# A change to a kernel

A Trainium2 kernel in raw Bass. Each change is traced through the code before it is run; then its result is given, and at the end why.

## The inputs

The reference program's inputs, by name, type and shape:

~~~text
L0_attn_hidden_states: float32 [4, 2048, 256]
L0_attn_in_proj_w: float32 [1024, 256]
L0_attn_conv_w: float32 [512, 4]
L0_attn_conv_b: float32 [512]
L0_attn_x_proj_w: float32 [96, 512]
L0_attn_dt_proj_w: float32 [512, 64]
L0_attn_dt_proj_b: float32 [512]
L0_attn_A_log: float32 [512, 16]
L0_attn_D_param: float32 [512]
L0_attn_out_proj_w: float32 [256, 512]
L0_ffn_w1_w: float32 [1024, 256]
L0_ffn_w1_s: float32 [1024]
L0_ffn_w2_w: float32 [1024, 256]
L0_ffn_w2_s: float32 [1024]
L0_ffn_h1_w: float32 [1024, 1024]
L0_ffn_h1_s: float32 [1024]
L0_ffn_h2_w: float32 [1024, 1024]
L0_ffn_h2_s: float32 [1024]
L0_ffn_w3_w: float32 [256, 1024]
L0_ffn_w3_s: float32 [256]
~~~

## The kernel

This version passes the check below. Parts that the changes do not touch are left out, as marked.

~~~python
import concourse.bass as bass
from concourse import mybir
from contextlib import ExitStack
import numpy as np
F32 = mybir.dt.float32
F32R = mybir.dt.float32r
I32 = mybir.dt.int32
ALU = mybir.AluOpType
ACT = mybir.ActivationFunctionType
P = 128
BATCH, SEQ, DM = 4, 2048, 256
DI, NS, DTR, TAPS = 512, 16, 64, 4
DH = 1024
NT = 512
TILES_B = SEQ // NT
TILES = BATCH * TILES_B
KM, KI, KH = DM // P, DI // P, DH // P
SUB = NT // P
GD = P // NS
NG = DI // GD
GC = P // GD
QUADS = NG // 4
HALF = P // 2
HRING = 8
EPS = 1e-5
EXP_LN = "natural_log_exp_and_others"
RSQRT_SEED = float(0x5F3759DF)
def group_place(g):
    chunk, k = divmod(g, GC)
    quadrant, step = k % 4, k // 4
    return chunk, quadrant, step
class Tile:
    def __init__(self, b, tt):
        self.b, self.tt = b, tt
    def count(self, per_tile, n):
        return self.b * (self.OF_STEP * per_tile) + (self.tt * per_tile + n)
    def following(self):
        if self.tt + 1 < self.OF_STEP:
            return type(self)(self.b, self.tt + 1)
        return type(self)(self.b + 1, 0)
class SeqTile(Tile):
    OF_STEP = TILES_B
class PairTile(Tile):
    OF_STEP = 2
OPENING = SeqTile(0, 0)
PAST = SeqTile(BATCH, 0)
def rstd_newton(dve, link, var4, y4, a4):
    link(dve.tensor_scalar(var4[:], var4[:], EPS, None, ALU.add))
    link(dve.tensor_scalar(a4[:].bitcast(I32), var4[:].bitcast(I32), 1, None, ALU.logical_shift_right))
    link(dve.tensor_scalar(y4[:].bitcast(I32), a4[:].bitcast(I32), -1.0, RSQRT_SEED, ALU.mult, ALU.add))
    for _ in range(4):
        link(dve.tensor_tensor(a4[:], y4[:], y4[:], ALU.mult))
        link(dve.tensor_tensor(a4[:], a4[:], var4[:], ALU.mult))
        link(dve.tensor_scalar(a4[:], a4[:], -0.5, 1.5, ALU.mult, ALU.add))
        link(dve.tensor_tensor(y4[:], y4[:], a4[:], ALU.mult))
def mamba_stage(nc, sems, xT, x, in_wT, conv_w, conv_b, xp_wT, dt_wT, dt_b, A_log, D_param, out_wT,
                pick, fold, ident, x1):
    ctx = ExitStack()
    with ctx:
        def sb(name, shape, dt=F32):
            return ctx.enter_context(nc.sbuf_tensor(name, shape, dt))
        def sem(name):
            return sems.enter_context(nc.semaphore(name))
        w_in = sb("w_in", [P, KM, 2 * DI])
        w_xp = sb("w_xp", [P, KI, DTR + 2 * NS])
        w_dt = sb("w_dt", [DTR, DI])
        w_out = sb("w_out", [P, KI, DM])
        w_conv = sb("w_conv", [P, KI, TAPS, P])
        pick_r = sb("pick_r", [P, HALF // GD, P], F32R)
# ... lines 70 to 72 left out
        cb = sb("cb", [P, KI])
# ... lines 74 to 77 left out
        xT_sb = sb("xT_sb", [P, KM, NT])
        x_nat = sb("x_nat", [P, SUB, DM])
        res = sb("res", [P, SUB, DM])
        xb = sb("xb", [P, KI, TAPS - 1 + NT])
        uz = [sb(f"uz{i}", [P, 2 * KI, NT]) for i in range(2)]
        d_parts = [sb(f"d_parts{i}", [P, 2, KI, NT], F32R) for i in range(2)]
        du_parts = [sb(f"du_parts{i}", [P, 2, KI, NT], F32R) for i in range(2)]
# ... lines 85 to 100 left out
        bank = [ctx.enter_context(nc.psum_tensor(f"bank{i}", [P, NT], F32)) for i in range(8)]
        p_mm, p_d, p_du, p_y = bank[0:2], bank[2:4], bank[4:6], bank[6:8]
# ... lines 103 to 107 left out
        x_mm, z_mm, conv_mm, xd_mm, rows_mm, dt_mm, out_mm = (
            sem(s) for s in ("x_mm", "z_mm", "conv_mm", "xd_mm", "rows_mm", "dt_mm", "out_mm"))
        x_sb, z_sb, conv_sb, xd_sb, rows_sb, dt_sb, out_sb = (
            sem(s) for s in ("x_sb", "z_sb", "conv_sb", "xd_sb", "rows_sb", "dt_sb", "out_sb"))
        halo, silu = sem("halo"), sem("silu")
# ... lines 113 to 115 left out
        d_bc, du_bc = sem("d_bc"), sem("du_bc")
        decay = sem("decay")
        dub = sem("dub")
        scanned = sem("scanned")
# ... lines 120 to 126 left out
        WEIGHTS = 12
        @block.sync
        def _(sp):
# ... lines 130 to 144 left out
            def load_xT(t):
                row = t.b if isinstance(t.b, int) else t.b % BATCH
                sp.dma_start(xT_sb[:], xT[row, :, t.tt * NT:(t.tt + 1) * NT]
                             .rearrange("(k p) t -> p k t", p=P)).then_inc(xT_in, 16)
            load_xT(OPENING)
            with sp.Fori(0, BATCH) as b:
                for tt in range(TILES_B):
                    t = SeqTile(b, tt)
                    nxt = t.following()
                    sp.wait_ge(z_mm, t.count(KI, KI))
                    sp.sem_inc(waited, 1)
                    load_xT(nxt)
                    sp.wait_ge(out_sb, t.count(SUB, 1))
                    sp.sem_inc(waited, 1)
                    sp.dma_start(x_nat[:], x[b, tt * NT:(tt + 1) * NT, :]
                                 .rearrange("(s p) c -> p s c", p=P)).then_inc(x_in, 16)
                    sp.wait_ge(ln_out, t.count(SUB, SUB))
                    sp.sem_inc(waited, 1)
                    sp.dma_start(x1[b, tt * NT:(tt + 1) * NT, :]
                                 .rearrange("(s p) c -> p s c", p=P), res[:]).then_inc(x1_out, 16)
            sp.wait_ge(x1_out, 16 * TILES + 16)
        @block.tensor
        def _(pe):
            pe.wait_ge(weights_in, 16 * WEIGHTS)
            pe.wait_ge(consts, 2)
            pe.sem_inc(folded, 2)
            def front(t, i):
                par = t.tt % 2
                if i < 4:
                    if i == 0:
                        pe.wait_ge(xT_in, t.count(16, 16))
                    if i < 2:
                        if t is not OPENING:
                            pe.wait_ge(out_sb, SeqTile(t.b, t.tt - 1).count(SUB, 1))
                    else:
                        pe.wait_ge(x_sb, t.count(KI, i - 1))
                    for k in range(KM):
                        last = pe.matmul(p_mm[i % 2][:], w_in[:, k, i * P:(i + 1) * P], xT_sb[:, k, :],
                                         start=k == 0, stop=k == KM - 1)
                    last.then_inc(x_mm, 1)
                elif i < 8:
                    j = i - 4
                    if j < 2:
                        pe.wait_ge(x_sb, t.count(KI, j + 3))
                    else:
                        pe.wait_ge(z_sb, t.count(KI, j - 1))
                    for k in range(KM):
                        last = pe.matmul(p_mm[j % 2][:], w_in[:, k, DI + j * P:DI + (j + 1) * P],
                                         xT_sb[:, k, :], start=k == 0, stop=k == KM - 1)
                    last.then_inc(z_mm, 1)
                elif i < 16:
                    j, half = divmod(i - 8, 2)
                    if half == 0:
                        if j < 2:
                            pe.wait_ge(z_sb, t.count(KI, j + 3))
                        else:
                            pe.wait_ge(conv_sb, t.count(KI, j - 1))
                        pe.wait_ge(x_sb, t.count(KI, KI))
                    for k in (2 * half, 2 * half + 1):
                        last = pe.matmul(p_mm[j % 2][:], w_conv[:, j, k, :], xb[:, j, k:k + NT],
                                         start=k == 0, stop=k == TAPS - 1)
                    if half:
                        last.then_inc(conv_mm, 1)
                elif i in (20, 21):
                    if i == 20:
                        pe.wait_ge(conv_sb, t.count(KI, KI - 1))
                        pe.wait_ge(silu, t.count(1, 1))
                    for k in (2 * (i - 20), 2 * (i - 20) + 1):
                        last = pe.matmul(p_mm[0][0:DTR + 2 * NS, :], w_xp[:, k, :], uz[par][:, k, :],
                                         start=k == 0, stop=k == KI - 1)
                    if i == 21:
                        last.then_inc(xd_mm, 1)
                elif i == 23:
                    pe.wait_ge(conv_sb, t.count(KI, KI))
                    pe.wait_ge(xd_sb, t.count(1, 1))
                    for m in range(2):
                        pe.matmul(p_mm[1 - m][:], spread_bc[DTR:DTR + 2 * NS, m, :],
                                  xd[DTR:DTR + 2 * NS, :], start=True, stop=True).then_inc(rows_mm, 1)
                elif i in (25, 30, 35, 40):
                    c = (i - 25) // 5
                    if c < 2:
                        pe.wait_ge(rows_sb, t.count(2, c + 1))
                    else:
                        pe.wait_ge(dt_sb, t.count(KI, c - 1))
                    pe.matmul(p_mm[1 - c % 2][:], w_dt[:, c * P:(c + 1) * P], xd[0:DTR, :],
                              start=True, stop=True).then_inc(dt_mm, 1)
            def spread(t, g):
                chunk, quadrant, step = group_place(g)
                par, half = t.tt % 2, quadrant // 2
                which = (quadrant % 2) * 4 + step
                pe.wait_ge(scanned, t.count(NG, g + 1))
                if quadrant % 4 == 0 and step == 0:
                    pe.wait_ge(d_lo, t.count(2 * KI, 2 * chunk + 2))
                    pe.wait_ge(du_lo, t.count(2 * KI, 2 * chunk + 2))
                pe.matmul(p_d[g % 2][:], pick_r[:, which, :], d_parts[par][:, half, chunk, :],
                          start=True, stop=True).then_inc(d_bc, 1)
                pe.matmul(p_du[g % 2][:], pick_r[:, which, :], du_parts[par][:, half, chunk, :],
                          start=True, stop=True).then_inc(du_bc, 1)
            def fold_quad(t, q):
                chunk, step = divmod(q, 4)
                if step == 0:
                    pe.wait_ge(y_sb, t.count(KI, chunk + 1))
                pe.wait_ge(hc_done, t.count(NG, 4 * q + 4 + HRING))
                for k in range(4):
                    last = pe.matmul(p_y[chunk % 2][32 * k:32 * k + 32, :], fold_w[:, step, :],
                                     hc[:, (4 * q + k) % HRING, :], start=step == 0, stop=step == 3,
                                     tile_position=(0, 32 * k))
                last.then_inc(folded, 1)
            def project(t, s):
                if s == 0:
                    pe.wait_ge(gated, t.count(KI, KI))
                if s < 2:
                    pe.wait_ge(dt_sb, t.following().count(KI, 3 + s))
                else:
                    pe.wait_ge(out_sb, t.count(SUB, s))
                zs = uz[t.tt % 2]
                for k in range(KI):
                    last = pe.matmul(p_mm[s % 2][:, 0:DM], zs[:, KI + k, s * P:(s + 1) * P],
                                     w_out[:, k, :], start=k == 0, stop=k == KI - 1)
                last.then_inc(out_mm, 1)
            for i in range(48):
                front(OPENING, i)
            for g in range(GC):
                spread(OPENING, g)
                if g % 4 == 3 and g > 3:
                    fold_quad(OPENING, g // 4 - 1)
            with pe.Fori(0, BATCH) as b:
                for tt in range(TILES_B):
                    t = SeqTile(b, tt)
                    nxt = t.following()
                    for i in range(NG):
                        now, g = (t, i + GC) if i < NG - GC else (nxt, i + GC - NG)
                        spread(now, g)
                        if i < 48:
                            front(nxt, i)
                        elif 56 <= i < 60:
                            project(t, i - 56)
                        if g % 4 == 3:
                            fold_quad(*((now, g // 4 - 1) if g > 3 else (t, QUADS - 1)))
            fold_quad(PAST, 3)
        @block.scalar
        def _(act):
# ... lines 287 to 290 left out
            act.wait_ge(zeroed, 1)
            act.activation(state[:], zeros[:], ACT.Copy).then_inc(saved, 16)
            def front(t, i):
                par = t.tt % 2
                if i == 0:
                    if t.tt == 0:
                        if t is not OPENING:
                            act.wait_ge(conv_mm, SeqTile(t.b, -1).count(KI, KI))
                        act.activation(xb[:, :, 0:TAPS - 1],
                                       zeros[:, 0:KI * (TAPS - 1)].rearrange("p (k w) -> p k w", k=KI),
                                       ACT.Copy).then_inc(halo, 1)
                    else:
                        act.wait_ge(conv_mm, SeqTile(t.b, t.tt - 1).count(KI, KI))
                        act.wait_ge(x_sb, SeqTile(t.b, t.tt - 1).count(KI, KI))
                        act.activation(xb[:, :, 0:TAPS - 1], xb[:, :, NT:NT + TAPS - 1],
                                       ACT.Copy).then_inc(halo, 1)
                elif i < 5:
                    j = i - 1
                    act.wait_ge(halo, t.count(1, 1))
                    act.wait_ge(x_mm, t.count(KI, j + 1))
                    act.activation(xb[:, j, TAPS - 1:], p_mm[j % 2][:], ACT.Copy).then_inc(x_sb, 1)
                elif i < 9:
                    j = i - 5
                    act.wait_ge(z_mm, t.count(KI, j + 1))
                    act.activation(uz[par][:, KI + j, :], p_mm[j % 2][:], ACT.Copy).then_inc(z_sb, 1)
                elif i in (10, 12, 14, 16):
                    j = (i - 10) // 2
                    act.wait_ge(conv_mm, t.count(KI, j + 1))
                    act.activation(uz[par][:, j, :], p_mm[j % 2][:], ACT.Identity,
                                   bias=cb[:, j:j + 1]).then_inc(conv_sb, 1)
                elif i == 18:
                    act.wait_ge(z_sb, t.count(KI, KI))
                    act.wait_ge(conv_sb, t.count(KI, KI))
                    act.activation(uz[par][:], uz[par][:], ACT.Silu).then_inc(silu, 1)
                    act.preload_act_table_set(EXP_LN)
                elif i == 22:
                    act.wait_ge(xd_mm, t.count(1, 1))
                    act.activation(xd[:], p_mm[0][0:DTR + 2 * NS, :], ACT.Copy).then_inc(xd_sb, 1)
                elif i == 24:
                    for m, rows in enumerate((b_rows, c_rows)):
                        act.wait_ge(rows_mm, t.count(2, m + 1))
                        act.activation(rows[par][:], p_mm[1 - m][:], ACT.Copy).then_inc(rows_sb, 1)
                for c in range(KI):
                    k, step = c % 2, i - 25 - 5 * c
                    n = t.count(4 * KI, 4 * c)
                    x_ps = p_mm[1 - c % 2]
                    if step == 1:
                        act.wait_ge(dt_mm, t.count(KI, c + 1))
                        if t is not OPENING or c > 1:
                            act.wait_ge(sp_dve, t.count(3 * KI, 3 * c - 3))
                            act.wait_ge(du_lo, t.count(2 * KI, 2 * c - 2))
                        act.activation(sp_e[k][:], x_ps[:], ACT.Abs, bias=dtb[:, c:c + 1]).then_inc(sp_act, 1)
                        act.wait_ge(sp_act, n + 1)
                        act.activation(sp_e[k][:], sp_e[k][:], ACT.Exp, scale=-1.0).then_inc(sp_act, 1)
                    elif step == 2:
                        act.wait_ge(sp_act, n + 2)
                        act.activation(sp_w[k][:], sp_e[k][:], ACT.Identity, bias=1.0).then_inc(sp_act, 1)
                        if t is not OPENING or c:
                            act.wait_ge(sp_dve, t.count(3 * KI, 3 * c))
                        act.activation(sp_l[:], sp_e[k][:], ACT.Ln, bias=1.0).then_inc(sp_act, 1)
                    elif step == 3:
                        act.activation(sp_r[k][:], x_ps[:], ACT.Relu, bias=dtb[:, c:c + 1]).then_inc(dt_sb, 1)
                    elif step == 6:
                        act.wait_ge(sp_dve, t.count(3 * KI, 3 * c + 3))
# ... lines 355 to 358 left out
            def split_high(parts, src, c, done):
                act.activation(parts[0:HALF, 0, c, :], src[0:HALF, :], ACT.Copy).then_inc(done, 1)
                act.activation(parts[HALF:P, 1, c, :], src[HALF:P, :], ACT.Copy).then_inc(done, 1)
            def scan_slot(t, g):
                act.wait_ge(d_bc, t.count(NG, g + 1))
                chunk, quadrant, step = group_place(g)
                act.activation(p_d[g % 2][:], p_d[g % 2][:], ACT.Exp,
                               scale=a_neg[:, g:g + 1]).then_inc(decay, 1)
            def save(t, q):
                act.wait_ge(scanned, t.count(NG, 4 * q + 4 + 2))
                slot = (4 * q) % HRING
                src = (zeros[:, 0:4] if t.tt == TILES_B - 1 else
                       h[:, slot:slot + 4, NT - 1:NT].rearrange("p a b -> p (a b)"))
                act.activation(state[:, 4 * q:4 * q + 4], src, ACT.Copy).then_inc(saved, 1)
            for i in range(49):
                front(OPENING, i)
            for g in range(GC):
                scan_slot(OPENING, g)
                if g % 4 == 2 and g > 3:
                    save(OPENING, g // 4 - 1)
            with act.Fori(0, BATCH) as b:
                for tt in range(TILES_B):
                    t = SeqTile(b, tt)
                    nxt = t.following()
                    for i in range(NG):
                        now, g = (t, i + GC) if i < NG - GC else (nxt, i + GC - NG)
                        scan_slot(now, g)
                        if g % 4 == 2:
# ... lines 387 to 389 left out
        def _(pool):
            pool.memset(zeros[:], 0.0).then_inc(zeroed, 1)
            pool.sem_inc(hc_done, HRING)
            def times_c(t, g):
                pool.wait_ge(scanned, t.count(NG, g + 1 + 2))
                if g == 0:
                    pool.wait_ge(rows_sb, t.count(2, 2))
                if g % 4 == 0:
                    pool.wait_ge(folded, t.count(QUADS, g // 4 + 1))
                s = g % HRING
                pool.tensor_tensor(hc[:, s, :], h[:, s, :], c_rows[t.tt % 2][:], ALU.mult).then_inc(hc_done, 1)
            def front(t, i):
                for c in range(KI):
                    if i == 25 + 5 * c + 6:
                        k = c % 2
                        pool.wait_ge(sp_dve, t.count(3 * KI, 3 * c + 3))
                        pool.wait_ge(silu, t.count(1, 1))
                        pool.tensor_tensor(sp_w[k][:], sp_r[k][:], uz[t.tt % 2][:, c, :],
                                           ALU.mult).then_inc(du, 1)
            def gate(t, c):
                pool.wait_ge(y_sb, t.count(KI, c + 1 + 2))
                zs = uz[t.tt % 2]
                pool.tensor_tensor(zs[:, KI + c, :], zs[:, c, :], zs[:, KI + c, :], ALU.mult).then_inc(gated, 1)
            for i in range(49):
                front(OPENING, i)
            for g in range(1, GC):
                times_c(OPENING, g - 1)
            with pool.Fori(0, BATCH) as b:
                for tt in range(TILES_B):
                    t = SeqTile(b, tt)
                    nxt = t.following()
                    for i in range(NG):
                        times_c(*((t, i + GC - 1) if i <= NG - GC else (nxt, i + GC - 1 - NG)))
                        front(nxt, i)
                        if i % GC == 6:
                            gate(t, i // GC)
            times_c(PAST, GC - 1)
        @block.vector
        def _(dve):
            dve.wait_ge(weights_in, 16 * WEIGHTS)
            ident_sb = uz[1][:, 2, 0:P]
            dve.tensor_copy(pick_r[:], uz[1][:, 0:2, :].rearrange("p a (g m) -> p (a g) m", m=P))
            dve.tensor_copy(spread_bc[:], uz[1][:, 2, P:3 * P].rearrange("p (a m) -> p a m", m=P))
            for j in range(KI):
                for k in range(TAPS):
                    last = dve.tensor_scalar(w_conv[:, j, k, :], ident_sb, taps[:, j, k:k + 1], None, ALU.mult)
            last.then_inc(consts, 1)
            dve.wait_ge(a_exp, 1)
            dve.tensor_scalar(a_neg[:], a_neg[:], -1.0, None, ALU.mult).then_inc(consts, 1)
            dve.sem_inc(scanned, 2)
            dve.sem_inc(y_sb, 2)
            dve.sem_inc(out_sb, 1)
            dve.sem_inc(x1_out, 16)
            def times_b(t, g):
                dve.wait_ge(du_bc, t.count(NG, g + 1))
                if g == 0:
                    dve.wait_ge(rows_sb, t.count(2, 2))
                dve.tensor_tensor(db[g % 2][:], p_du[g % 2][:], b_rows[t.tt % 2][:], ALU.mult).then_inc(dub, 1)
            def scan(t, g):
                dve.wait_ge(decay, t.count(NG, g + 1))
                dve.wait_ge(dub, t.count(NG, g + 1))
                if g % 4 == 0:
                    dve.wait_ge(saved, t.count(QUADS, g // 4 + QUADS - 1))
                dve.wait_ge(hc_done, t.count(NG, g + 1))
                dve.tensor_tensor_scan(h[:, g % HRING, :], p_d[g % 2][:], db[g % 2][:], state[:, g:g + 1],
                                       ALU.mult, ALU.add).then_inc(scanned, 1)
            def front(t, i):
                par = t.tt % 2
                for c in range(KI):
                    k, step = c % 2, i - 25 - 5 * c
                    n = t.count(3 * KI, 3 * c)
                    if step == 3:
                        dve.wait_ge(sp_act, t.count(4 * KI, 4 * c + 4))
                        dve.scalar_tensor_tensor(out=sp_w[k][:], in0=sp_w[k][:], scalar=-1.0, in1=sp_l[:],
                                                 op0=ALU.add, op1=ALU.subtract).then_inc(sp_dve, 1)
                    elif step == 4:
                        dve.wait_ge(sp_dve, n + 1)
                        dve.scalar_tensor_tensor(out=sp_e[k][:], in0=sp_w[k][:], scalar=0.0, in1=sp_e[k][:],
                                                 op0=ALU.max, op1=ALU.subtract).then_inc(sp_dve, 1)
                    elif step == 5:
                        dve.wait_ge(sp_dve, n + 2)
                        dve.wait_ge(dt_sb, t.count(KI, c + 1))
                        dve.tensor_tensor(sp_r[k][:], sp_r[k][:], sp_e[k][:], ALU.subtract).then_inc(sp_dve, 1)
                    elif step == 7:
                        dve.wait_ge(d_hi, t.count(2 * KI, 2 * c + 2))
                        split_low(d_parts[par], sp_r[k], c, d_lo)
                    elif step == 9:
                        dve.wait_ge(du_hi, t.count(2 * KI, 2 * c + 2))
                        split_low(du_parts[par], sp_w[k], c, du_lo)
            def split_low(parts, src, c, done):
                dve.tensor_tensor(parts[HALF:P, 0, c, :], src[0:HALF, :],
                                  parts[0:HALF, 0, c, :].bitcast(F32), ALU.subtract).then_inc(done, 1)
                dve.tensor_tensor(parts[0:HALF, 1, c, :], src[HALF:P, :],
                                  parts[HALF:P, 1, c, :].bitcast(F32), ALU.subtract).then_inc(done, 1)
            def skip(t, c):
                u = uz[t.tt % 2][:, c, :]
                dve.wait_ge(folded, t.count(QUADS, 4 * c + 4 + 2))
                dve.scalar_tensor_tensor(out=u, in0=u, scalar=dpar[:, c:c + 1], in1=p_y[c % 2][:],
                                         op0=ALU.mult, op1=ALU.add).then_inc(y_sb, 1)
            def residual(t, s):
                dve.wait_ge(out_mm, t.count(SUB, s + 1))
                if s == 0:
                    dve.wait_ge(x_in, t.count(16, 16))
                dve.tensor_tensor(res[:, s, :], p_mm[s % 2][:, 0:DM], x_nat[:, s, :], ALU.add).then_inc(out_sb, 1)
            N_LN = 1 + 3 + 16
            def norm(t):
                count = [0]
                def link(ins):
                    count[0] += 1
                    ins.then_inc(ln_dve, 1)
                    dve.wait_ge(ln_dve, t.count(SUB * 2 + N_LN, count[0]))
                dve.wait_ge(out_sb, t.count(SUB, SUB + 1))
                for s in range(SUB):
                    last = dve.bn_stats(stats[:, s, :], res[:, s, :])
                    last.then_inc(ln_dve, 1)
                dve.wait_ge(ln_dve, t.count(SUB * 2 + N_LN, SUB))
                dve.sem_inc(waited, 1)
                for s in range(SUB):
                    dve.bn_aggr(mv[:, s, :], stats[:, s, :]).then_inc(ln_dve, 1)
                count[0] = 2 * SUB
                dve.wait_ge(ln_dve, t.count(SUB * 2 + N_LN, 2 * SUB))
                link(dve.tensor_copy(var4[:], mv[:, :, 1:2].rearrange("p a b -> p (a b)")))
                rstd_newton(dve, link, var4, y4, a4)
                for s in range(SUB):
                    dve.tensor_scalar(res[:, s, :], res[:, s, :], mv[:, s, 0:1], y4[:, s:s + 1],
                                      ALU.subtract, ALU.mult).then_inc(ln_out, 1)
            for i in range(50):
                front(OPENING, i)
            for g in range(GC):
                times_b(OPENING, g)
                if g:
                    scan(OPENING, g - 1)
            with dve.Fori(0, BATCH) as b:
                for tt in range(TILES_B):
                    t = SeqTile(b, tt)
                    nxt = t.following()
                    for i in range(NG):
                        now, g = (t, i + GC) if i < NG - GC else (nxt, i + GC - NG)
                        times_b(now, g)
# ... lines 529 to 539 left out
W_COLS = (2 * KM + 2 * KH) * DH + KH * DM
W1_AT, W2_AT, H1_AT, H2_AT, W3_AT = 0, KM * DH, 2 * KM * DH, (2 * KM + KH) * DH, (2 * KM + 2 * KH) * DH
def ffn_stage(nc, sems, ctx, split, branch, weights, x1, scales, s3, ident, out):
    tag = "s_" if split else "g_"
    WT = F32R if split else F32
    parts = 2 if split else 1
    def sb(name, shape, dt=F32):
        return ctx.enter_context(nc.sbuf_tensor(tag + name, shape, dt))
    def sem(name):
        return sems.enter_context(nc.semaphore(tag + name))
# ... lines 550 to 561 left out
    bank = [ctx.enter_context(nc.psum_tensor(f"{tag}bank{i}", [P, NT], F32)) for i in range(8)]
# ... lines 563 to 572 left out
    STEPS = TILES // PairTile.OF_STEP
# ... lines 574 to 577 left out
    def _(sp):
        def body():
# ... lines 580 to 583 left out
            def load(t):
                row = t.b * (2 * NT) + t.tt * NT
                if t is not first:
                    row = row % (BATCH * SEQ)
                sp.dma_start(x_nat[t.tt][:], x1[bass.ds(row, NT), :].rearrange("(s p) c -> p s c", p=P))\
                  .then_inc(x_in[t.tt], 16)
            load(first)
            with sp.Fori(0, STEPS) as b:
                for tt in range(2):
                    t = PairTile(b, tt)
                    sp.wait_ge(summed, t.count(SUB, SUB))
                    sp.sem_inc(waited, 1)
                    load(t.following())
                    sp.wait_ge(ln_out, t.count(SUB, SUB))
                    sp.sem_inc(waited, 1)
                    sp.dma_start(out[bass.ds(b * (2 * NT) + tt * NT, NT), :]
                                 .rearrange("(s p) c -> p s c", p=P), res[:]).then_inc(stored, 16)
# ... lines 601 to 603 left out
    def _(pe):
        def body():
            pe.wait_ge(consts_in, 16 * 6)
            def product(dst, n_k, w_at, ins, rows_w, cols, wait=None):
                for k in range(n_k):
                    if wait:
                        wait(k)
                    for j in range(parts):
                        last = pe.matmul(dst, weights[:, w_at + k * rows_w + cols:w_at + k * rows_w + cols + P],
                                         ins[j][:, k, :], start=k == 0 and j == 0,
                                         stop=k == n_k - 1 and j == parts - 1)
                return last
            def transposes(t):
                pe.wait_ge(x_in[t.tt], t.b * 16 + 16)
                for k in range(KM):
                    if t is not first:
                        pe.wait_ge(scaled, PairTile(t.b, t.tt - 1).count(SUB, SUB))
                    for s in range(SUB):
                        last = pe.transpose(p_o[k][:, s * P:(s + 1) * P], x_nat[t.tt][:, s, k * P:(k + 1) * P],
                                            idn[:])
                    last.then_inc(tr_mm, 1)
            def gated(t):
                pe.wait_ge(xt_lo if split else xt_hi, t.count(KM, KM))
                for m in range(KH):
                    pe.wait_ge(silu, t.count(KH, m + 1))
                    product(p_w1[m % 2][:], KM, W1_AT, x_t[t.tt], DH, m * P).then_inc(w1_mm, 1)
                    pe.wait_ge(gate, t.count(KH, m + 1))
                    product(p_w2[m % 2][:], KM, W2_AT, x_t[t.tt], DH, m * P).then_inc(w2_mm, 1)
            def hidden(t, layer):
                w_at = (H1_AT, H2_AT)[layer]
                done = lo if split else (gate, gelu)[layer]
                def arrived(k):
                    if split:
                        pe.wait_ge(lo, t.count(L3, layer * KH + k + 1))
                    elif layer == 0:
                        pe.wait_ge(gate, t.count(KH, k + 1 + 2))
                    else:
                        pe.wait_ge(gelu, t.count(2 * KH, k + 1 + 2))
                for m in range(KH):
                    pe.wait_ge(gelu, t.count(2 * KH, layer * KH + m + 1))
                    product(p_h[m % 2][:], KH, w_at, acts[layer], DH, m * P,
                            arrived if m == 0 else None).then_inc(h_mm, 1)
                    if layer == 1 and m == 3:
                        transposes(t.following())
            def output(t):
                for s in range(SUB):
                    if s < 2:
                        nxt = t.following()
                        pe.wait_ge(xt_lo if split else xt_hi, nxt.count(KM, s + 1))
                    else:
                        pe.wait_ge(scaled, t.count(SUB, s - 1 + 4))
                    for k in range(KH):
# ... lines 656 to 660 left out
                        for j in range(parts):
                            last = pe.matmul(p_o[s % 2][:, 0:DM], acts[0][j][:, k, s * P:(s + 1) * P],
                                             weights[:, W3_AT + k * DM:W3_AT + (k + 1) * DM],
                                             start=k == 0 and j == 0, stop=k == KH - 1 and j == parts - 1)
                    last.then_inc(o_mm, 1)
            transposes(first)
            gated(first)
# ... lines 668 to 676 left out
    def _(act):
        def body():
# ... lines 679 to 681 left out
            def transposed(t):
                for k in range(KM):
                    act.wait_ge(tr_mm, t.count(KM, k + 1))
                    act.activation(x_t[t.tt][0][:, k, :], p_o[k][:], ACT.Copy).then_inc(xt_hi, 1)
            def high(t, c):
                if c < KH:
                    act.wait_ge(gate, t.count(KH, c + 1 + 2))
                else:
                    act.wait_ge(gelu, t.count(2 * KH, c - KH + 1 + 2))
                act.activation(acts[(c // KH) % 2][0][:, c % KH, :], hring[c % 3][:], ACT.Copy).then_inc(hi, 1)
            def gated(t):
                for m in range(KH):
                    act.wait_ge(w1_mm, t.count(KH, m + 1))
                    if m > 1 or t is not first:
                        act.wait_ge(gate, t.count(KH, m - 2 + 1 + 2))
                    act.activation(silu_t[m % 2][:], p_w1[m % 2][:], ACT.Silu,
                                   scale=sc[:, 0, m:m + 1]).then_inc(silu, 1)
                    if split and m:
                        high(t, m - 1)
                if split:
                    high(t, KH - 1)
# ... lines 703 to 727 left out
    def _(dve):
        def body():
# ... lines 730 to 734 left out
            def transposed(t):
                if split:
                    for k in range(KM):
                        dve.wait_ge(xt_hi, t.count(KM, k + 1))
                        dve.tensor_tensor(x_t[t.tt][1][:, k, :], p_o[k][:], x_t[t.tt][0][:, k, :].bitcast(F32),
                                          ALU.subtract).then_inc(xt_lo, 1)
            def low(t, c):
                a = acts[(c // KH) % 2]
                dve.wait_ge(hi, t.count(L3, c + 1))
                dve.tensor_tensor(a[1][:, c % KH, :], hring[c % 3][:], a[0][:, c % KH, :].bitcast(F32),
                                  ALU.subtract).then_inc(lo, 1)
# ... lines 746 to 758 left out
            def hidden(t, layer):
                for m in range(KH):
                    if split:
                        low(t, (layer + 1) * KH + m)
                    if layer == 1 and m == 4:
                        transposed(t.following())
            def residual(t):
                for s in range(SUB):
                    dve.wait_ge(o_mm, t.count(SUB, s + 1))
                    if s == 0:
                        dve.wait_ge(stored, t.count(16, 16))
                    dve.tensor_tensor(res[:, s, :], p_o[s % 2][:, 0:DM], s3b[:], ALU.mult).then_inc(scaled, 1)
                    dve.wait_ge(scaled, t.count(SUB, s + 1 + 4))
                    dve.tensor_tensor(res[:, s, :], res[:, s, :], x_nat[t.tt][:, s, :], ALU.add).then_inc(summed, 1)
            N_LN = 2 * SUB + 1 + 3 + 16
            def norm(t):
                count = [2 * SUB]
                def link(ins):
                    count[0] += 1
                    ins.then_inc(ln_dve, 1)
                    dve.wait_ge(ln_dve, t.count(N_LN, count[0]))
# ... lines 780 to 782 left out
                dve.wait_ge(ln_dve, t.count(N_LN, SUB))
                dve.sem_inc(waited, 1)
                for s in range(SUB):
                    dve.bn_aggr(mv[:, s, :], stats[:, s, :]).then_inc(ln_dve, 1)
# ... lines 787 to 803 left out
def weight_pieces(a):
    for name in ("w1T", "w2T", "h1T", "h2T", "w3T"):
        w = a[name]
        for k in range(w.shape[0] // P):
            yield w[k * P:(k + 1) * P, :]
def round_weights(nc, sems, ctx, a, flag):
# ... lines 810 to 813 left out
    weights = ctx.enter_context(nc.sbuf_tensor("weights_r", [P, W_COLS], F32R))
    with ExitStack() as own:
        stage = [own.enter_context(nc.sbuf_tensor(f"stage{i}", [P, DH], F32)) for i in range(ring)]
        lost = [own.enter_context(nc.sbuf_tensor(f"lost{i}", [P, DH], F32)) for i in range(2)]
        worst = own.enter_context(nc.sbuf_tensor("worst", [P, n], F32))
        top = own.enter_context(nc.sbuf_tensor("top", [P, 1], F32))
        exact = own.enter_context(nc.sbuf_tensor("exact", [P, 1], F32))
        ones = own.enter_context(nc.sbuf_tensor("ones", [P, 1], F32))
        total = own.enter_context(nc.psum_tensor("total", [P, 1], F32))
        loaded = [sems.enter_context(nc.semaphore(f"w_loaded{i}")) for i in range(ring)]
        rounded, measured, took, counted, checked, flag_out = (
            sems.enter_context(nc.semaphore(s)) for s in
            ("w_rounded", "w_measured", "w_took", "w_counted", "w_checked", "flag_out"))
        with nc.Block() as block:
            @block.sync
            def _(sp):
                for i, piece in enumerate(pieces):
                    if i >= ring:
                        sp.wait_ge(took, i - ring + 1)
                    sp.dma_start(stage[i % ring][:, 0:cols[i]], piece).then_inc(loaded[i % ring], 16)
            @block.scalar
            def _(act):
                for i in range(n):
                    act.wait_ge(loaded[i % ring], 16 * (i // ring + 1))
                    act.activation(weights[:, at[i]:at[i] + cols[i]], stage[i % ring][:, 0:cols[i]],
                                   ACT.Copy).then_inc(rounded, 1)
            @block.vector
            def _(dve):
# ... lines 842 to 862 left out
            def _(pe):
                pe.wait_ge(measured, n + 2)
                pe.matmul(total[0:1, :], ones[:], exact[:], start=True, stop=True).then_inc(counted, 1)
    return weights
def load_float32_weights(nc, sems, ctx, a, branch):
    weights = ctx.enter_context(nc.sbuf_tensor("weights_f32", [P, W_COLS], F32))
    loaded = sems.enter_context(nc.semaphore("weights_f32_in"))
    with nc.Block() as block:
        @block.sync
        def _(sp):
            def body():
                at = n = 0
                for piece in weight_pieces(a):
                    sp.dma_start(weights[:, at:at + piece.shape[1]], piece).then_inc(loaded, 16)
                    at += piece.shape[1]
                    n += 1
                sp.wait_ge(loaded, 16 * n)
            branch(sp, body)
    return weights
def program(nc, a, x1, out):
    with ExitStack() as sems:
# ... lines 884 to 888 left out
        flag = sems.enter_context(nc.sbuf_tensor("flag", [P, 1], I32))
        def when(value):
            def branch(eng, body):
                exact = eng.value_load(flag[0:1, 0:1], min_val=0, max_val=1)
                with eng.If(exact == value):
                    body()
            return branch
# ... lines 896 to 917 left out
def kernel(**inputs):
# ... lines 919 to 922 left out
    def column(x):
        return np.ascontiguousarray(x.reshape(-1, P).T)
# ... lines 925 to 939 left out
    aps = {k: nc.dram_tensor(f"in_{k}", x.shape, mybir.dt.from_np(x.dtype), kind="ExternalInput").ap()
           for k, x in arrays.items()}
    x1 = nc.dram_tensor("x1", (BATCH, SEQ, DM), F32, kind="Internal").ap()
    out = nc.dram_tensor("out", (BATCH, SEQ, DM), F32, kind="ExternalOutput").ap()
# ... lines 944 to 947 left out
~~~

## The check

Each version is built for the chip and then run in the instruction-level simulator with its race detector on. The run must end, and the outputs must be finite and agree with the reference within bounds. A version can fail by a data race, a semaphore race, a deadlock, NaN or inf, wrong values, a read of memory that it has not written, or a refusal by the build. The simulator fills memory that was never written with NaN and refuses most reads of bytes that still belong to an earlier tile.

## Change 1, to the kernel above

~~~diff
--- before.py
+++ after.py
@@ -42,6 +42,13 @@
     OF_STEP = TILES_B
 class PairTile(Tile):
     OF_STEP = 2
+Z_FROM, CONV_FROM, PRODUCTS = KI * KM, 2 * KI * KM, 2 * KI * KM + KI * TAPS
+SILU_SLOT, XD_SLOT, ROWS_SLOT, DT_SLOTS = 27, 29, 34, (36, 41, 46, 51)
+FRONT_SLOTS = 61
+def products_of(slot):
+    return range(min(slot * 5 // 4, PRODUCTS), min((slot + 1) * 5 // 4, PRODUCTS))
+def slot_after(product):
+    return product * 4 // 5 + 1 + (product * 4 % 5 > 0 and product not in products_of(product * 4 // 5))
 OPENING = SeqTile(0, 0)
 PAST = SeqTile(BATCH, 0)
 def rstd_newton(dve, link, var4, y4, a4):
@@ -168,60 +175,64 @@
             pe.wait_ge(weights_in, 16 * WEIGHTS)
             pe.wait_ge(consts, 2)
             pe.sem_inc(folded, 2)
-            def front(t, i):
-                par = t.tt % 2
-                if i < 4:
-                    if i == 0:
+            def x_product(t, j, k):
+                if k == 0:
+                    if j == 0:
                         pe.wait_ge(xT_in, t.count(16, 16))
-                    if i < 2:
-                        if t is not OPENING:
-                            pe.wait_ge(out_sb, SeqTile(t.b, t.tt - 1).count(SUB, 1))
-                    else:
-                        pe.wait_ge(x_sb, t.count(KI, i - 1))
-                    for k in range(KM):
-                        last = pe.matmul(p_mm[i % 2][:], w_in[:, k, i * P:(i + 1) * P], xT_sb[:, k, :],
-                                         start=k == 0, stop=k == KM - 1)
+                    if j >= 2:
+                        pe.wait_ge(x_sb, t.count(KI, j - 1))
+                    elif t is not OPENING:
+                        pe.wait_ge(out_sb, SeqTile(t.b, t.tt - 1).count(SUB, 1))
+                last = pe.matmul(p_mm[j % 2][:], w_in[:, k, j * P:(j + 1) * P], xT_sb[:, k, :],
+                                 start=k == 0, stop=k == KM - 1)
+                if k == KM - 1:
                     last.then_inc(x_mm, 1)
-                elif i < 8:
-                    j = i - 4
+            def z_product(t, j, k):
+                if k == 0:
                     if j < 2:
                         pe.wait_ge(x_sb, t.count(KI, j + 3))
                     else:
                         pe.wait_ge(z_sb, t.count(KI, j - 1))
-                    for k in range(KM):
-                        last = pe.matmul(p_mm[j % 2][:], w_in[:, k, DI + j * P:DI + (j + 1) * P],
-                                         xT_sb[:, k, :], start=k == 0, stop=k == KM - 1)
+                last = pe.matmul(p_mm[j % 2][:], w_in[:, k, DI + j * P:DI + (j + 1) * P], xT_sb[:, k, :],
+                                 start=k == 0, stop=k == KM - 1)
+                if k == KM - 1:
                     last.then_inc(z_mm, 1)
-                elif i < 16:
-                    j, half = divmod(i - 8, 2)
-                    if half == 0:
-                        if j < 2:
-                            pe.wait_ge(z_sb, t.count(KI, j + 3))
-                        else:
-                            pe.wait_ge(conv_sb, t.count(KI, j - 1))
-                        pe.wait_ge(x_sb, t.count(KI, KI))
-                    for k in (2 * half, 2 * half + 1):
-                        last = pe.matmul(p_mm[j % 2][:], w_conv[:, j, k, :], xb[:, j, k:k + NT],
-                                         start=k == 0, stop=k == TAPS - 1)
-                    if half:
-                        last.then_inc(conv_mm, 1)
-                elif i in (20, 21):
-                    if i == 20:
+            def conv_product(t, j, k):
+                if k == 0:
+                    if j < 2:
+                        pe.wait_ge(z_sb, t.count(KI, j + 3))
+                    else:
+                        pe.wait_ge(conv_sb, t.count(KI, j - 1))
+                last = pe.matmul(p_mm[j % 2][:], w_conv[:, j, k, :], xb[:, j, k:k + NT],
+                                 start=k == 0, stop=k == TAPS - 1)
+                if k == TAPS - 1:
+                    last.then_inc(conv_mm, 1)
+            def front(t, i):
+                par = t.tt % 2
+                for n in products_of(i):
+                    if n < Z_FROM:
+                        x_product(t, *divmod(n, KM))
+                    elif n < CONV_FROM:
+                        z_product(t, *divmod(n - Z_FROM, KM))
+                    else:
+                        conv_product(t, *divmod(n - CONV_FROM, TAPS))
+                if XD_SLOT <= i < XD_SLOT + KI:
+                    k = i - XD_SLOT
+                    if k == 0:
                         pe.wait_ge(conv_sb, t.count(KI, KI - 1))
                         pe.wait_ge(silu, t.count(1, 1))
-                    for k in (2 * (i - 20), 2 * (i - 20) + 1):
-                        last = pe.matmul(p_mm[0][0:DTR + 2 * NS, :], w_xp[:, k, :], uz[par][:, k, :],
-                                         start=k == 0, stop=k == KI - 1)
-                    if i == 21:
+                    last = pe.matmul(p_mm[0][0:DTR + 2 * NS, :], w_xp[:, k, :], uz[par][:, k, :],
+                                     start=k == 0, stop=k == KI - 1)
+                    if k == KI - 1:
                         last.then_inc(xd_mm, 1)
-                elif i == 23:
+                elif i == ROWS_SLOT:
                     pe.wait_ge(conv_sb, t.count(KI, KI))
                     pe.wait_ge(xd_sb, t.count(1, 1))
                     for m in range(2):
                         pe.matmul(p_mm[1 - m][:], spread_bc[DTR:DTR + 2 * NS, m, :],
                                   xd[DTR:DTR + 2 * NS, :], start=True, stop=True).then_inc(rows_mm, 1)
-                elif i in (25, 30, 35, 40):
-                    c = (i - 25) // 5
+                elif i in DT_SLOTS:
+                    c = DT_SLOTS.index(i)
                     if c < 2:
                         pe.wait_ge(rows_sb, t.count(2, c + 1))
                     else:
@@ -232,14 +243,15 @@
                 chunk, quadrant, step = group_place(g)
                 par, half = t.tt % 2, quadrant // 2
                 which = (quadrant % 2) * 4 + step
-                pe.wait_ge(scanned, t.count(NG, g + 1))
                 if quadrant % 4 == 0 and step == 0:
                     pe.wait_ge(d_lo, t.count(2 * KI, 2 * chunk + 2))
                     pe.wait_ge(du_lo, t.count(2 * KI, 2 * chunk + 2))
+                pe.wait_ge(dub, t.count(NG, g + 1))
+                pe.matmul(p_du[g % 2][:], pick_r[:, which, :], du_parts[par][:, half, chunk, :],
+                          start=True, stop=True).then_inc(du_bc, 1)
+                pe.wait_ge(scanned, t.count(NG, g + 1))
                 pe.matmul(p_d[g % 2][:], pick_r[:, which, :], d_parts[par][:, half, chunk, :],
                           start=True, stop=True).then_inc(d_bc, 1)
-                pe.matmul(p_du[g % 2][:], pick_r[:, which, :], du_parts[par][:, half, chunk, :],
-                          start=True, stop=True).then_inc(du_bc, 1)
             def fold_quad(t, q):
                 chunk, step = divmod(q, 4)
                 if step == 0:
@@ -262,7 +274,7 @@
                     last = pe.matmul(p_mm[s % 2][:, 0:DM], zs[:, KI + k, s * P:(s + 1) * P],
                                      w_out[:, k, :], start=k == 0, stop=k == KI - 1)
                 last.then_inc(out_mm, 1)
-            for i in range(48):
+            for i in range(FRONT_SLOTS):
                 front(OPENING, i)
             for g in range(GC):
                 spread(OPENING, g)
@@ -275,9 +287,8 @@
                     for i in range(NG):
                         now, g = (t, i + GC) if i < NG - GC else (nxt, i + GC - NG)
                         spread(now, g)
-                        if i < 48:
-                            front(nxt, i)
-                        elif 56 <= i < 60:
+                        front(nxt, i)
+                        if 56 <= i < 60:
                             project(t, i - 56)
                         if g % 4 == 3:
                             fold_quad(*((now, g // 4 - 1) if g > 3 else (t, QUADS - 1)))
@@ -304,34 +315,32 @@
                         act.wait_ge(x_sb, SeqTile(t.b, t.tt - 1).count(KI, KI))
                         act.activation(xb[:, :, 0:TAPS - 1], xb[:, :, NT:NT + TAPS - 1],
                                        ACT.Copy).then_inc(halo, 1)
-                elif i < 5:
-                    j = i - 1
-                    act.wait_ge(halo, t.count(1, 1))
-                    act.wait_ge(x_mm, t.count(KI, j + 1))
-                    act.activation(xb[:, j, TAPS - 1:], p_mm[j % 2][:], ACT.Copy).then_inc(x_sb, 1)
-                elif i < 9:
-                    j = i - 5
-                    act.wait_ge(z_mm, t.count(KI, j + 1))
-                    act.activation(uz[par][:, KI + j, :], p_mm[j % 2][:], ACT.Copy).then_inc(z_sb, 1)
-                elif i in (10, 12, 14, 16):
-                    j = (i - 10) // 2
-                    act.wait_ge(conv_mm, t.count(KI, j + 1))
-                    act.activation(uz[par][:, j, :], p_mm[j % 2][:], ACT.Identity,
-                                   bias=cb[:, j:j + 1]).then_inc(conv_sb, 1)
-                elif i == 18:
+                for j in range(KI):
+                    if i == slot_after(KM * j + KM - 1):
+                        act.wait_ge(halo, t.count(1, 1))
+                        act.wait_ge(x_mm, t.count(KI, j + 1))
+                        act.activation(xb[:, j, TAPS - 1:], p_mm[j % 2][:], ACT.Copy).then_inc(x_sb, 1)
+                    if i == slot_after(Z_FROM + KM * j + KM - 1):
+                        act.wait_ge(z_mm, t.count(KI, j + 1))
+                        act.activation(uz[par][:, KI + j, :], p_mm[j % 2][:], ACT.Copy).then_inc(z_sb, 1)
+                    if i == slot_after(CONV_FROM + TAPS * j + TAPS - 1):
+                        act.wait_ge(conv_mm, t.count(KI, j + 1))
+                        act.activation(uz[par][:, j, :], p_mm[j % 2][:], ACT.Identity,
+                                       bias=cb[:, j:j + 1]).then_inc(conv_sb, 1)
+                if i == SILU_SLOT:
                     act.wait_ge(z_sb, t.count(KI, KI))
                     act.wait_ge(conv_sb, t.count(KI, KI))
                     act.activation(uz[par][:], uz[par][:], ACT.Silu).then_inc(silu, 1)
                     act.preload_act_table_set(EXP_LN)
-                elif i == 22:
+                elif i == XD_SLOT + KI:
                     act.wait_ge(xd_mm, t.count(1, 1))
                     act.activation(xd[:], p_mm[0][0:DTR + 2 * NS, :], ACT.Copy).then_inc(xd_sb, 1)
-                elif i == 24:
+                elif i == ROWS_SLOT + 1:
                     for m, rows in enumerate((b_rows, c_rows)):
                         act.wait_ge(rows_mm, t.count(2, m + 1))
                         act.activation(rows[par][:], p_mm[1 - m][:], ACT.Copy).then_inc(rows_sb, 1)
                 for c in range(KI):
-                    k, step = c % 2, i - 25 - 5 * c
+                    k, step = c % 2, i - DT_SLOTS[c]
                     n = t.count(4 * KI, 4 * c)
                     x_ps = p_mm[1 - c % 2]
                     if step == 1:
@@ -370,7 +379,7 @@
                 src = (zeros[:, 0:4] if t.tt == TILES_B - 1 else
                        h[:, slot:slot + 4, NT - 1:NT].rearrange("p a b -> p (a b)"))
                 act.activation(state[:, 4 * q:4 * q + 4], src, ACT.Copy).then_inc(saved, 1)
-            for i in range(49):
+            for i in range(FRONT_SLOTS):
                 front(OPENING, i)
             for g in range(GC):
                 scan_slot(OPENING, g)
@@ -400,7 +409,7 @@
                 pool.tensor_tensor(hc[:, s, :], h[:, s, :], c_rows[t.tt % 2][:], ALU.mult).then_inc(hc_done, 1)
             def front(t, i):
                 for c in range(KI):
-                    if i == 25 + 5 * c + 6:
+                    if i == DT_SLOTS[c] + 6:
                         k = c % 2
                         pool.wait_ge(sp_dve, t.count(3 * KI, 3 * c + 3))
                         pool.wait_ge(silu, t.count(1, 1))
@@ -410,7 +419,7 @@
                 pool.wait_ge(y_sb, t.count(KI, c + 1 + 2))
                 zs = uz[t.tt % 2]
                 pool.tensor_tensor(zs[:, KI + c, :], zs[:, c, :], zs[:, KI + c, :], ALU.mult).then_inc(gated, 1)
-            for i in range(49):
+            for i in range(FRONT_SLOTS):
                 front(OPENING, i)
             for g in range(1, GC):
                 times_c(OPENING, g - 1)
@@ -437,6 +446,7 @@
             dve.wait_ge(a_exp, 1)
             dve.tensor_scalar(a_neg[:], a_neg[:], -1.0, None, ALU.mult).then_inc(consts, 1)
             dve.sem_inc(scanned, 2)
+            dve.sem_inc(dub, 2)
             dve.sem_inc(y_sb, 2)
             dve.sem_inc(out_sb, 1)
             dve.sem_inc(x1_out, 16)
@@ -444,10 +454,11 @@
                 dve.wait_ge(du_bc, t.count(NG, g + 1))
                 if g == 0:
                     dve.wait_ge(rows_sb, t.count(2, 2))
+                dve.wait_ge(scanned, t.count(NG, g + 1))
                 dve.tensor_tensor(db[g % 2][:], p_du[g % 2][:], b_rows[t.tt % 2][:], ALU.mult).then_inc(dub, 1)
             def scan(t, g):
                 dve.wait_ge(decay, t.count(NG, g + 1))
-                dve.wait_ge(dub, t.count(NG, g + 1))
+                dve.wait_ge(dub, t.count(NG, g + 1 + 2))
                 if g % 4 == 0:
                     dve.wait_ge(saved, t.count(QUADS, g // 4 + QUADS - 1))
                 dve.wait_ge(hc_done, t.count(NG, g + 1))
@@ -456,7 +467,7 @@
             def front(t, i):
                 par = t.tt % 2
                 for c in range(KI):
-                    k, step = c % 2, i - 25 - 5 * c
+                    k, step = c % 2, i - DT_SLOTS[c]
                     n = t.count(3 * KI, 3 * c)
                     if step == 3:
                         dve.wait_ge(sp_act, t.count(4 * KI, 4 * c + 4))
@@ -513,7 +524,7 @@
                 for s in range(SUB):
                     dve.tensor_scalar(res[:, s, :], res[:, s, :], mv[:, s, 0:1], y4[:, s:s + 1],
                                       ALU.subtract, ALU.mult).then_inc(ln_out, 1)
-            for i in range(50):
+            for i in range(FRONT_SLOTS):
                 front(OPENING, i)
             for g in range(GC):
                 times_b(OPENING, g)
~~~

### Trace

1. The hunks, in order:
   - Constants: `products_of` and `slot_after`; `PRODUCTS` = 32, `Z_FROM` = 8, `CONV_FROM` = 16. The dt slots move from 25/30/35/40 to 36/41/46/51, and `FRONT_SLOTS` = 61.
   - PE `front`: the x, z and conv products into `p_mm` are spread one or two per slot. `pe.wait_ge(x_sb, t.count(KI, KI))` is removed from conv. The xd products move to 29..32 and rows to 34.
   - `spread`: the `p_du` matmul goes first, behind `dub`; `p_d` follows, behind `scanned`.
   - PE loops: 61 opening slots, and `front(nxt, i)` is now beside `project` at 56..59.
   - ACT `front`: slots are derived by `slot_after`; Silu 27, xd copy 33, rows 35. The opening runs 61 slots.
   - Pool `front`: the `du` product is at `DT_SLOTS[c] + 6`.
   - DVE: `sem_inc(dub, 2)`, a `scanned` wait in `times_b`, the `dub` wait in `scan` raised by 2, and new slots.

2. Slot arithmetic. `products_of` gives 0:{0}, 1:{1}, 2:{2}, 3:{3,4}, 4:{5}, 7:{8,9}, 11:{13,14}, 23:{28,29}, 24:{30}, 25:{31}. `slot_after(1)`: 4//5 = 0, and 1 is absent from {0}, giving 2. `slot_after(3)` = 4, `slot_after(5)` = 5, `slot_after(7)` = 7. For z, products 9, 11, 13, 15 give 8, 10, 12, 13. For conv, products 19, 23, 27, 31 give 16, 20, 23, 26. Each is later than its product's slot, and each of the 32 products occurs once.

3. Can PE slots and ACT slots block each other? Product 4 (x, j=2) in slot 3 needs `x_sb` 1 from ACT slot 2. Product 10 (slot 8) needs `x_sb` 4 from slot 7. Product 14 (slot 11) needs `z_sb` 2 from slot 10. Conv product 24 (slot 19) needs `conv_sb` 1 from slot 16, and product 28 (slot 23) needs 2 from slot 20. xd at 29 needs Silu at 27, rows at 34 need the copy at 33, and dt at 36 needs the rows at 35. Every wait points to an earlier slot, so no cycle appears here.

4. The removed `x_sb` wait: does conv still see `xb`? `z_product` with j=1, k=0 executes `pe.wait_ge(x_sb, t.count(KI, j + 3))`, which is 4 for the first tile. It precedes every conv product in the same queue, so all `xb` writes are ordered before conv. The halo is included, because each x copy waits on `halo`.

5. `spread` and `dub`. With 2 preloaded, `dub >= g + 1` means `times_b` 0..g-2 are complete: g=2 needs 3, i.e. times_b(0); g=63 needs 64, i.e. 0..61. That is the last reader of `p_du[g % 2]`. The raised wait `g + 1 + 2` in `scan` means times_b(g) itself is complete. `db[g % 2]` was read by scan(g-2), and `dve.wait_ge(scanned, t.count(NG, g + 1))` covers that. `p_d` keeps its `scanned` wait. DVE issues times_b(g), then scan(g-1), so these waits point backwards. The preload is issued before the first `times_b`, and the values only rise.

6. Parts buffers. DVE finishes chunk 0 at 36+9 = 45, before spread(nxt, 0) at i=48. Chunk 3 ends at 51+9 = 60, inside `FRONT_SLOTS`. Parity separates nxt's parts from those still read for t.

7. `p_mm` at the late dt products. c=2 (slot 46) writes `p_mm[1]`. c=3 (slot 51) writes `p_mm[1 - 3 % 2]` = `p_mm[0]`. ACT reads `p_mm[0]` for c=3 twice: Abs at step 1 (slot 52), and `act.activation(sp_r[k][:], x_ps[:], ACT.Relu, ...)` with `.then_inc(dt_sb, 1)` at step 3 (slot 54). The Relu is the fourth `dt_sb` increment of nxt.

8. Next writer of `p_mm[0]`: project(t, 0) at i=56, into `p_mm[s % 2][:, 0:DM]`. Its wait is `pe.wait_ge(dt_sb, t.following().count(KI, 3 + s))`, so for s=0 the value is 3. That is the Relu of c=2, which read `p_mm[1]`, not the Relu of c=3. Does another wait order the c=3 Relu before this matmul?

9. Through `scanned`: at i=56, g is 8 of nxt, and spread needs 9 relative to nxt, i.e. scans 0..6. scan(6) needs decay(6), done by ACT in iteration 54. The printed ACT loop has `scan_slot(now, g)` first in the iteration, and `front` can only follow it, in the left-out lines. So decay(6) precedes the Relu of slot 54 in the ACT queue. decay(7), which follows it, is needed only by scan(7), which spread waits for at i=57. The `dub` wait of 9 covers times_b(0..6), which do not depend on the Relu.

10. Through DVE `front`: scan(6) is issued in DVE iteration 55, since it is paired with times_b(7). By then DVE has done step 3 of c=3 (slot 54), which waits `sp_act` 16. Those four increments are Abs, Exp, Identity and Ln, ending at ACT slot 53; the Relu increments only `dt_sb`. The DVE wait for `dt_sb` 4 is step 5, slot 56, after scan(6). In the old schedule that step was slot 45, so scans awaited by PE well before i=56 carried the order. Moving c=3 to 51 removes that indirect cover.

11. Through `gated`: gate(t, 3) is Pool iteration 54 and waits for `y_sb` of skip(t, 3). `skip` waits `folded`, whose last quad of t is issued by PE at i=51. The DVE call site of `skip` is left out; only a site after DVE slot 56's `scan` would bring the Relu along, and a gate at `i % GC == 6` points to an earlier one. Pool's own c=3 product, which does wait `sp_dve` for c=3, is slot 57. fold_quad(nxt, 0) at i=55 needs `hc_done` for group 3 only, and `y_sb` only to skip(t, 2).

12. Thus PE may start project(t, 0) in `p_mm[0]` while ACT is still to read the c=3 dt result there. The Trainium skill's PSUM page says two engines on one bank and quadrant at the same time raise a collision, and that guarding has to be by bank × quadrant. Both touch the bank in all four quadrants. project(t, 1) waits for 4 and is safe.

13. Remaining places. The opening has no `project`. `front(nxt, 0)` still waits for `out_sb` of the preceding tile's work before reusing `p_mm`. New PSUM operands are fp32 on PE, ACT and DVE as before; Pool touches only SBUF. No space changes.

14. Weighing: slots, the `dub` counters and the new waits close. The open pair is the c=3 Relu read of `p_mm[0]` (ACT slot 54) against the first projection (PE slot 56), guarded by a `dt_sb` value one too low and no longer covered indirectly. It recurs in every tile. A race report is forecast; the unseen `skip` site is the main residual doubt.

Verdict before the run: it fails with a data race (chance of passing: 12 in 100).

### Result

The version failed with a data race.

~~~text
PsumBankConflict: PSUM bank conflict (core 0): PE WRITE(bank0) and the earlier Activation READ(bank0) both use PSUM bank 0, partitions 0-31, and nothing orders them: the earlier instruction is Activation instruction #192 and engine PE is only synchronized with Activation instructions through #188.
Prior Instruction I-3268 : ACT Activation out=[dt.float32@sp_r1_set:[[512, 128], [1, 512]]] in=[dt.float32@bank0_set:[[512, 128], [1, 512]], dt.float32@dtb_set+3:[[4, 128], [1, 1]], 1, 0] func=ActivationFunctionType.Relu  update:S[dt_sb]++1
Current Instruction I-851 :  PE Matmult wait:S[dt_sb]>=R[PE_tmp_402] out=[dt.float32@bank0_set:[[512, 128], [1, 256]]] in=[dt.float32@w_out_set:[[1024, 128], [1, 256]], dt.float32@uz0_set+2048:[[4096, 128], [1, 128]]] start_tensor_calc=True stop_tensor_calc=False tile_size=(128, 128) tile_position=(0, 0) 
~~~

## Trying a fix

Steps 7 and 8 found it: Activation #192 (`sp_r1`, `dtb_set+3`) is the c=3 Relu on bank 0, and PE I-851, waiting on `dt_sb`, is synchronized only through #188. The repair must count that fourth `dt_sb` increment for s=0; s=1 already does.

~~~diff
--- before.py
+++ after.py
@@ -267,5 +267,5 @@
                     pe.wait_ge(gated, t.count(KI, KI))
                 if s < 2:
-                    pe.wait_ge(dt_sb, t.following().count(KI, 3 + s))
+                    pe.wait_ge(dt_sb, t.following().count(KI, KI))
                 else:
                     pe.wait_ge(out_sb, t.count(SUB, s))
~~~

Both first projections now wait for `dt_sb` to include all four Relus of the next tile, the value s=1 already used, so bank 0 is read before PE overwrites it. No count or space changes. The fourth Relu is in ACT slot 54, before PE slot 56, and needs `dt_mm` from PE slot 51, so no cycle appears. A second fault in the left-out DVE or ACT call sites is the remaining risk, and it looks small. Chance of passing: 88 in 100.

The patched version passed the check.

The run confirms that the fourth `dt_sb` increment orders the c=3 Relu before `project(t, 0)`; the patched version was not run on a chip. The patch cures the fault. It gives up only the unsafe overlap of that Relu with the first projection, and leaves the rest of the change in place. The wait for s=1 keeps its value, and the printed lines show no other place to mend.

## Why change 1 failed

Two engines' accesses to one PSUM bank and quadrant must be ordered; the rule is in the message and on the Trainium skill's PSUM page. Before the change the c=3 Relu was at slot 43, and DVE waited for its increment at slot 45, ahead of scans that PE awaits before slot 56. That page reports the collision on trn2 as error 1004 with mostly wrong read data, so a chip run in which the two accesses overlap would be harmed.

The trace in hindsight. The forecast was right, by the real cause. Steps 7 to 10 decided it, and they hold. Step 9 placed `front` after `scan_slot` in partly left-out ACT lines, and step 11 left the call site of `skip` open. The message settles that no path through them orders the pair. The pass of the patched version supports the trace's finding that the slot tables and `dub` counts hold in the simulator, though no run tested those hunks alone.

To carry over. When work moves to later slots of a software pipeline, recount every wait guarding a reused PSUM bank against the last reader of that same bank. A wait one count low may have been covered only by other engines' waits at the old distance.
